# A change to a kernel

A Trainium2 kernel in Tile. Each change is traced through the code before it is run; then its result is given, and at the end why.

## The inputs

The reference program's inputs, by name, type and shape:

~~~text
x: float32 [4, 64, 64, 256]
L0_conv_in_w: float32 [256, 256]
L0_conv_in_b: float32 [256]
L0_conv_out_w: float32 [256, 256]
L0_conv_out_b: float32 [256]
L0_conv_off_w: float32 [256, 144]
L0_conv_off_b: float32 [144]
L0_conv_mask_w: float32 [256, 72]
L0_conv_mask_b: float32 [72]
L0_conv_dw_k: float32 [256, 1, 3, 3]
L0_conv_bn_g: float32 [256]
L0_conv_bn_b: float32 [256]
L0_conv_bn_m: float32 [256]
L0_conv_bn_v: float32 [256]
L1_attn_Wt: float32 [256, 32]
L1_attn_Wx: float32 [32, 256]
L1_attn_bh: float32 [32]
L1_attn_Wa: float32 [32, 1]
L1_attn_ba: float32 [1]
L1_ffn_attention_mask: float32 [8, 1, 1, 4096]
L1_ffn_wr: float32 [256, 1]
L1_ffn_br: float32 [1]
L1_ffn_w1: float32 [256, 1024]
L1_ffn_b1: float32 [1024]
L1_ffn_w2: float32 [1024, 256]
L1_ffn_b2: float32 [256]
~~~

## The kernel

This version passes the check below. Parts that the changes do not touch are left out, as marked.

~~~python
from contextlib import ExitStack, contextmanager
from types import SimpleNamespace
import concourse.bass as bass
import concourse.tile as tile
from concourse import mybir
from concourse._compat import with_exitstack
from concourse.masks import make_identity
F32 = mybir.dt.float32
I32 = mybir.dt.int32
AF = mybir.ActivationFunctionType
ALU = mybir.AluOpType
AX = mybir.AxisListType
PSUM = bass.MemoryType.PSUM
P = 128
NB, H, W, C = 4, 64, 64, 256
L = H * W
NT = L // P
# ... lines 18 to 20 left out
CG = C // G
GH = G // CC
PITCH = 66
MP = 68
NPOS = MP * MP
SLAB = 8
# ... lines 27 to 33 stand in the diff
PVB = 8
REACH = 40.0
KH = 2048
FF = 1024
NSEL = L // 2 - 1
NSORT = L // 2
@with_exitstack
def layers_kernel(ctx: ExitStack, tc: tile.TileContext, a, out: bass.AP):
# ... lines 42 to 46 left out
    def scratch(name, shape, dtype=F32):
        return [nc.dram_tensor(f"{name}{n}", shape, dtype, kind="Internal").ap() for n in range(NB)]
    xp_d = scratch("xp", [CC, P, MP * MP])
    tab_d = scratch("tab", [NPOS * G, 2 * CG])
# ... lines 51 to 53 left out
    t2_d = scratch("t2", [L, C])
    qf_d = scratch("qf", [P, 2, L])
    sort_d = scratch("sort", [L, C + 4])
    const = ctx.enter_context(tc.tile_pool(name="const", bufs=1))
# ... lines 58 to 66 left out
    ident = const.tile([P, P], F32, name="ident")
    make_identity(nc, ident)
    perm = const.tile([P, CG, GH], F32, name="perm")
    nc.vector.tensor_copy(perm, ident.rearrange("p (g e) -> p e g", g=GH))
    permf = perm.rearrange("p e g -> p (e g)")
    eps5 = const.tile([P, 1], F32, name="eps5")
    nc.vector.memset(eps5, 1e-5)
    one_c = const.tile([P, 1], F32, name="one_c")
    nc.vector.memset(one_c, 1.0)
    large = const.tile([P, NB], I32, name="large")
# ... lines 77 to 83 stand in the diff
    gi = const.tile([P, GP], F32, name="gi")
    with tc.tile_pool(name="iot", bufs=1) as iot:
        it = iot.tile([P, 3, GP], I32, name="it")
        nc.gpsimd.iota(it[:, 0], pattern=[[0, G], [1, 3], [0, 3]], base=0, channel_multiplier=0)
        nc.gpsimd.iota(it[:, 1], pattern=[[0, 3 * G], [1, 3]], base=0, channel_multiplier=0)
        nc.gpsimd.iota(it[:, 2], pattern=[[1, G], [0, K2]], base=G * (MP + 1), channel_multiplier=0)
        nc.vector.tensor_copy(txy, it[:, 0:2])
        nc.vector.tensor_copy(gi, it[:, 2])
    def inv_std(pool, var, n, tag):
        r = pool.tile([P, n], F32, tag=tag, name=tag)
        nc.scalar.activation(r, var, AF.Sqrt, bias=eps5)
        nc.vector.reciprocal(r, r)
        return r
    cb = ctx.enter_context(tc.tile_pool(name="cb", bufs=1))
# ... lines 98 to 110 left out
    nc.vector.tensor_scalar(bqk[U : 2 * U], bqk[U : 2 * U], -1.0, None, ALU.mult)
    nc.vector.tensor_scalar(wa2[U : 2 * U], wa2[U : 2 * U], -1.0, None, ALU.mult)
# ... lines 113 to 116 left out
    nc.vector.tensor_reduce(top, war, AX.X, ALU.add)
# ... lines 118 to 120 left out
    csel = cb.tile([P, 2], F32, name="csel")
    with tc.tile_pool(name="selp", bufs=1) as sp, tc.tile_pool(name="ps_c", bufs=2, space=PSUM) as ps_c:
# ... lines 123 to 130 left out
        for j in range(2):
            nc.vector.tensor_scalar(wqk[:, :, 2 * j + 1, :], wqk[:, :, 2 * j, :], -1.0, None, ALU.mult)
# ... lines 133 to 141 left out
        acc = sp.tile([P, P], F32, name="acc")
        for blk, (size, first, count) in enumerate(((5, 0, 4), (6, 20, 2))):
            nc.vector.tensor_scalar(grp[:, 0:1], fp[:, 1:2], float(first), None, ALU.subtract)
            nc.vector.memset(grp[:, 1:2], 0.0)
            for c in range(1, count):
                nc.vector.tensor_scalar(grp[:, 2:3], grp[:, 0:1], float(size * c), None, ALU.is_ge)
                nc.vector.tensor_add(grp[:, 1:2], grp[:, 1:2], grp[:, 2:3])
            nc.vector.scalar_tensor_tensor(
                grp[:, 2:3], grp[:, 1:2], -float(size), grp[:, 0:1], ALU.mult, ALU.add
            )
            nc.vector.memset(acc, 0.0)
            for b in range(size):
# ... lines 154 to 157 left out
                nc.vector.tensor_scalar(grp[:, 3:4], grp[:, 2:3], float(b), 2.0, ALU.is_equal, ALU.mult)
                nc.vector.tensor_scalar(bitf, bitf, fp[:, 0:1], grp[:, 3:4], ALU.is_equal, ALU.mult)
                nc.vector.tensor_add(acc, acc, bitf)
            nc.gpsimd.iota(bit, pattern=[[1, count], [0, P // count]], base=0, channel_multiplier=0)
            nc.vector.tensor_copy(bitf, bit)
            nc.vector.tensor_scalar(bitf, bitf, grp[:, 1:2], None, ALU.is_equal)
            nc.vector.tensor_mul(sel[:, blk], acc, bitf)
            pc = ps_c.tile([P, 1], F32, tag="pw", name="pc")
            nc.tensor.matmul(pc, sel[: 2 * U, blk], wa2[: 2 * U], start=True, stop=True)
            nc.vector.tensor_scalar(csel[:, blk : blk + 1], pc, 0.5, None, ALU.mult)
# ... lines 168 to 180 left out
    with tc.tile_pool(name="iot2", bufs=1) as iot:
# ... lines 182 to 184 left out
        nc.vector.tensor_copy(tok[:, :, 0], it)
        it3 = iot.tile([P, P], I32, name="it3")
        nc.gpsimd.iota(it3, pattern=[[1, P]], base=0, channel_multiplier=0)
        nc.vector.tensor_copy(slotr, it3)
        nc.gpsimd.iota(part, pattern=[[0, 1]], base=0, channel_multiplier=1)
        nc.vector.tensor_copy(spare, part)
# ... lines 191 to 197 stand in the diff
    @contextmanager
    def scope(*pools):
        with ExitStack() as st:
            for name, bufs, psum in pools:
                kw = {"space": PSUM} if psum else {}
                setattr(S, name, st.enter_context(tc.tile_pool(name=name, bufs=bufs, **kw)))
            yield
            for name, _, _ in pools:
                delattr(S, name)
    keep = tc.keep_in_program_order
    class Pinned:
        def __getattr__(self, name):
            op = getattr(nc.vector, name)
            return lambda *args, **kw: keep(op(*args, **kw))
    pinned = Pinned()
    def offsets_and_weights(images, slab, rows_bufs):
        ca = S.a_one
        inw = load_const(ca, "inw", [P, CC, C], a["L0_conv_in_w"].rearrange("(k p) f -> p k f", p=P))
        inwp = ca.tile([P, CC, CC, CG, GH], F32, name="inwp")
# ... lines 217 to 259 left out
        for tap in range(K2):
            nc.vector.tensor_scalar(diag[:, tap], ident, dwk[:, 1, tap : tap + 1], None, ALU.mult)
        def front(n):
# ... lines 263 to 268 left out
            for s in range(8):
# ... lines 270 to 283 left out
                yield
# ... lines 285 to 299 left out
            nc.vector.scalar_tensor_tensor(gm, gm, -1.0, gr, ALU.mult, ALU.mult)
# ... lines 301 to 306 left out
        for _ in front(images[0]):
            pass
        for at, n in enumerate(images):
            xn = xns.pop(n)
            after = front(images[at + 1]) if at + 1 < len(images) else iter(())
            tabw = tab_d[n].rearrange("(q g) c -> q (g c)", g=G)
            def projection(s):
# ... lines 314 to 331 left out
                for o in range(0, 16 * MP, P):
                    m = min(P, 16 * MP - o)
                    pt = S.a_t.tile([P, 2, CC, P], F32, tag="pt", name="ptc")
                    tb = S.a_ld.tile([P, CC, GH, 2, CG], F32, tag="tb", name="tb")
# ... lines 336 to 341 left out
            def convolution(s):
# ... lines 343 to 357 left out
                acc = x1[:, 0].rearrange("p (r w) -> p r w", w=W)
                for tap in range(K2):
                    src = xn[:, 0, r0 + tap // 3 : r0 + tap // 3 + 2 * slab, tap % 3 : tap % 3 + W]
                    if tap == 0:
                        nc.vector.tensor_scalar(acc, src, dwk[:, 0, 0:1], None, ALU.mult)
                    else:
                        nc.vector.scalar_tensor_tensor(acc, src, dwk[:, 0, tap : tap + 1], acc, ALU.mult, ALU.add)
                nc.scalar.activation(x1[:, 0], x1[:, 0], AF.Silu, bias=bnsh[:, 0:1], scale=bns[:, 0:1])
            def taps(s):
                x1 = x1s.pop(s)
                raw = S.a_wk.tile([P, slab, 3 * GP], F32, tag="raw", name="raw")
                for t in range(0, slab, 2):
# ... lines 370 to 376 left out
                    nc.vector.tensor_tensor(
                        raw[:, t : t + 2, :], po, omb.to_broadcast([P, 2, 3 * GP]), ALU.add
# ... lines 379 to 382 left out
                nc.vector.tensor_reduce(red, m3, AX.X, ALU.max)
# ... lines 384 to 386 left out
            def window(s):
                raw, m3, red, rbc = raws.pop(s)
                nc.vector.tensor_reduce(red, m3, AX.X, ALU.add)
                nc.vector.reciprocal(red, red)
                nc.vector.tensor_tensor(m3, m3, rbc, ALU.mult)
# ... lines 392 to 399 left out
                nc.vector.tensor_reduce(omax[:, n, s * slab : (s + 1) * slab], hat[:, 1], AX.X, ALU.max)
# ... lines 401 to 403 left out
                for ey in range(3):
                    my = S.a_w1p.tile([P, slab, GP], F32, tag="my", name="my", bufs=2)
                    nc.vector.tensor_mul(my, raw[:, :, 2 * GP :], hat[:, ey, :, GP:])
                    for ex in range(3):
                        mxy = S.a_w1p.tile([P, slab, GP], F32, tag="mxy", name="mxy", bufs=2)
                        nc.vector.tensor_mul(mxy, my, hat[:, ex, :, :GP])
                        blk = w5[:, :, ex : ex + 3, ey : ey + 3]
                        nc.vector.tensor_tensor(
                            blk, blk, mxy.rearrange("p t (g i j) -> p (t g) i j", i=3, j=3), ALU.add
# ... lines 413 to 425 left out
            for s in range(ns):
# ... lines 427 to 432 left out
                for _ in range(8 // ns):
                    next(after, None)
            for _ in after:
                pass
    def positions(fl, vec):
# ... lines 438 to 440 left out
        before = [S.two.tile([P, NT], F32, tag=f"bf{i}", name=f"bf{i}") for i in range(2)]
# ... lines 442 to 451 left out
    def list_tokens(n):
        while bank_taken():
            yield
        fl = S.two.tile([P, NT], F32, tag="fl", name="fl")
# ... lines 456 to 458 left out
        nc.vector.tensor_scalar(sl, sl, 1.0, None, ALU.add)
        nc.vector.tensor_mul(sl, sl, fl)
        nc.vector.tensor_scalar(sl, sl, -1.0, None, ALU.add)
        pl = S.ps_m.tile([P, 2], F32, tag="pm", name="pl")
        for i in range(NT):
            oh = S.sb.tile([P, P], F32, tag="oh", name="oh")
            nc.vector.tensor_scalar(oh, slotr, sl[:, i : i + 1], None, ALU.is_equal)
            nc.tensor.matmul(pl, oh, tok[:, i, :], start=(i == 0), stop=(i == NT - 1))
        ls = S.two.tile([P, 2], F32, tag="ls", name="ls")
# ... lines 468 to 473 left out
    def exact_rows(n, uf, out_rows):
# ... lines 475 to 480 left out
        nc.vector.tensor_scalar(rf, rf, float(n * L), None, ALU.add)
# ... lines 482 to 488 left out
            out=rw, out_offset=None, in_=raw_d[n],
            in_offset=bass.IndirectOffsetOnAxis(ap=ri[:, 0:1], axis=0),
        )
        xr = S.sb.tile([P, C], F32, tag="xr", name="xre")
        nc.gpsimd.indirect_dma_start(
# ... lines 494 to 505 stand in the diff
        nc.vector.tensor_copy(ti, pos)
        nc.vector.tensor_copy(fl, ti)
        nc.vector.tensor_tensor(gt, fl, pos, ALU.is_gt)
        nc.vector.tensor_sub(fl, fl, gt)
        nc.vector.tensor_sub(pos, pos, fl)
        nc.vector.scalar_tensor_tensor(gt[:, 0], fl[:, 1], float(MP), fl[:, 0], ALU.mult, ALU.add)
# ... lines 512 to 517 stand in the diff
        for dy in range(2):
            nc.vector.tensor_mul(wg[:, :, dy, 1], fl[:, dy], pos[:, 0])
            nc.vector.tensor_sub(wg[:, :, dy, 0], fl[:, dy], wg[:, :, dy, 1])
        so = S.dn.tile([P, G, CG], F32, tag="so", name="so")
        for g in range(G):
            ga = S.dn.tile([P, K2, 2, 2, CG], F32, tag="ga", name="ga")
            for s in range(K2):
                for dy in range(2):
                    keep(nc.gpsimd.indirect_dma_start(
                        out=ga[:, s, dy].rearrange("p c e -> p (c e)"), out_offset=None, in_=tab_d[n],
                        in_offset=bass.IndirectOffsetOnAxis(
                            ap=ti[:, dy, g * K2 + s : g * K2 + s + 1], axis=0
# ... lines 530 to 544 stand in the diff
        pt = S.ps_m.tile([P, CC, P], F32, tag="pm", name="pso")
        sof = so.rearrange("p g e -> p (g e)")
        for k in range(CC):
# ... lines 548 to 553 stand in the diff
        tt = S.dn.tile([P, C], F32, tag="tte", name="tte")
        nc.vector.tensor_add(tt, xr, outb)
        nc.vector.tensor_add(tt, pm, tt)
        out_rows.append((ui, tt))
    def put_rows(n, ui, tt):
        nc.gpsimd.indirect_dma_start(
# ... lines 560 to 565 stand in the diff
        single = exact_rows(n, uf, exact)
        for c in range(L // CH):
            ac = S.dn.tile([P, CC, CH], F32, tag="ac", name="ac", bufs=min(depth, 2))
            for f in range(CC):
                xs = S.dn.tile([P, CH // W + 4, MP], F32, tag="xs2", name="xs2", bufs=min(depth, 2))
                o = c * (CH // W) * MP
                nc.sync.dma_start(
                    out=xs.rearrange("p r w -> p (r w)"), in_=xp_d[n][f, :, o : o + (CH // W + 4) * MP]
                )
                for d in range(ND):
                    wb = S.dn.tile([P, CH], F32, tag="wb", name="wb", bufs=2 * depth)
                    nc.sync.dma_start(
                        out=wb, in_=wt_d[n][f, d : GH * ND : ND, c * CH : (c + 1) * CH].partition_broadcast(CG)
                    )
                    src = xs[:, d % WIN : d % WIN + CH // W, d // WIN : d // WIN + W]
                    if d == 0:
                        pr = ac[:, f, :]
                    else:
                        prt = S.dn.tile([P, CH], F32, tag="prd", name="prd", bufs=min(depth, 2))
                        pr = prt
                    keep(nc.vector.tensor_tensor(
# ... lines 587 to 602 stand in the diff
                nc.sync.dma_start(out=xr, in_=x_d[n, g * P : (g + 2) * P].rearrange("(t p) c -> p t c", p=P))
                pm = S.ps_m.tile([P, 2, C], F32, tag="pm", name="pmo")
                for j in range(2):
                    for k in range(CC):
                        nc.tensor.matmul(
# ... lines 608 to 624 stand in the diff
            ("smp", 2, 0), ("two", 2, 0), ("sb", 2, 0), ("dn", 1, 0), ("ps_t", 1, 1), ("ps_m", 1, 1)
        ):
            cur = S.two.tile([P, 1], F32, tag="cur", name="cur")
            nc.vector.tensor_copy(cur, part)
            with tc.For_i(0, NT, 1):
                exact = []
                for _ in exact_rows(n, cur, exact):
                    pass
                put_rows(n, *exact[0])
                nc.vector.tensor_scalar(cur, cur, float(P), None, ALU.add)
    def normalise(v, mv):
        r = inv_std(S.two, mv[:, :, 1], NT, "lnr")
        for i in range(NT):
            nc.vector.tensor_scalar(
                v[:, i, :C], v[:, i, :C], mv[:, i, 0:1], r[:, i : i + 1], ALU.subtract, ALU.mult
            )
    def row_stats(mv, row, vec=nc.vector):
# ... lines 642 to 651 stand in the diff
                out=v[:, 4 * s : 4 * s + 4, :C],
                in_=src[s * 512 : (s + 1) * 512].rearrange("(t p) c -> p t c", p=P),
            )
    def transpose4(dst, src, vec=nc.vector):
        pt = S.ps_d.tile([P, CC, 512], F32, tag="d", name="ptt")
        for k in range(CC):
# ... lines 658 to 660 left out
    def attention_prep(n, v, kf, vec):
        nc.gpsimd.memset(v[:, :, C:], 1.0)
        load_tokens(v, t_d[n])
        yield
        mv = S.two.tile([P, NT, 2], F32, tag="mv", name="mv1")
        for i in range(NT):
            row_stats(mv[:, i, :], v[:, i, :C], vec)
            if i % 4 == 3:
                yield
        r = inv_std(S.two, mv[:, :, 1], NT, "lnr")
        nm = S.two.tile([P, NT], F32, tag="lnm", name="lnm")
        vec.scalar_tensor_tensor(nm, mv[:, :, 0], -1.0, r, ALU.mult, ALU.mult)
        for i in range(NT):
            nc.scalar.activation(v[:, i, :C], v[:, i, :C], AF.Identity, bias=nm[:, i : i + 1], scale=r[:, i : i + 1])
        yield
        least = S.two.tile([P, 8], F32, tag="least", name="least")
        pqs, mms, pks = {}, {}, {}
        def units(s):
            vT = S.rp.tile([P, CC, 512], F32, tag="r", name="vT")
# ... lines 680 to 686 left out
        def below_zero(s):
            mms[s] = S.sb.tile([P, 512], F32, tag="mm", name="mm", bufs=1)
            vec.tensor_scalar(mms[s], pqs.pop(s), bqk, 0.0, ALU.add, ALU.min)
        def products(s):
            o = slice(s * 512, (s + 1) * 512)
            mm = mms.pop(s)
            half = slice(2 * U, 4 * U)
            pk = S.ps_d.tile([P, 2, 512], F32, tag="d", name="pk")
            for blk in range(2):
                nc.tensor.matmul(pk[:, blk, :], sel[half, blk, :], mm[half], start=True, stop=True)
            nc.scalar.activation(kf[:, :, o], pk, AF.Exp)
            pks[s] = pk
            half = slice(0, 2 * U)
            pf = S.ps_d.tile([P, 2, 512], F32, tag="d", name="pf")
            for blk in range(2):
                nc.tensor.matmul(pf[:, blk, :], sel[half, blk, :], mm[half], start=True, stop=True)
            qe = S.rp.tile([P, 2, 512], F32, tag="r", name="qe")
# ... lines 704 to 707 left out
        for s in range(8):
            if s < 7:
                units(s + 1)
            yield
            products(s)
            vec.tensor_reduce(least[:, s : s + 1], pks.pop(s).rearrange("p b q -> p (b q)"), AX.X, ALU.min)
            yield
            if s < 7:
                below_zero(s + 1)
            yield
        ls = S.two.tile([P, 1], F32, tag="lsm", name="lsm")
        vec.tensor_reduce(ls, least, AX.X, ALU.min)
        pl = S.ps_n.tile([1, P], F32, tag="n", name="plm")
        nc.tensor.matmul(pl, ls, ident, start=True, stop=True)
        lo = S.two.tile([1, 2], F32, tag="lo", name="lo")
        vec.tensor_reduce(lo[:, 0:1], pl, AX.X, ALU.min)
        vec.tensor_scalar(lo[:, 0:1], lo[:, 0:1], -REACH, None, ALU.is_lt)
# ... lines 725 to 731 stand in the diff
            qf = S.qp.tile([P, 2, 512], F32, tag="qf", name="qf")
# ... lines 733 to 739 stand in the diff
                return [(0, slice(U * g, U * (g + 1))) for g in (2 * pair, 2 * pair + 1)]
            return [(1, slice(2 * U * g, 2 * U * (g + 1))) for g in range(2)]
        def below_line(b, pair):
            q, kt = divmod(b, NT)
            d = S.ps_d.tile([P, 2, 512], F32, tag="d", name="d")
            for j, (blk, g) in enumerate(parts(pair)):
                keep(nc.tensor.matmul(
                    d[:, j, :], kf[g, blk, rows(kt)], qs[q][0][g, blk, :], start=True, stop=True
                ))
            return d
        def above_line(b, pair):
            q, kt = divmod(b, NT)
            ns = []
            for j, (blk, g) in enumerate(parts(pair)):
                nn = S.ps_n.tile([P, 512], F32, tag="n", name="nn")
                keep(nc.tensor.matmul(nn, kf[g, blk, rows(kt)], qs[q][1][g, blk, :], start=True, stop=True))
                ns.append(nn)
# ... lines 757 to 763 stand in the diff
                pend.extend((b - PVB + 1, j, h) for j in range(4) for h in range(2))
        def gather_values():
            if not pend:
                return
            b0, j, h = pend.pop(0)
            q, k0 = divmod(b0, NT)
            if h == 0:
                pv_t = S.ps_m.tile([P, C + 1], F32, tag="pm", name="pv")
                acc["pv"] = pv_t
            pv = acc["pv"]
            hp = PVB // 2
            for i in range(h * hp, (h + 1) * hp):
                keep(nc.tensor.matmul(
                    pv, ets[b0 + i][:, rows(j)], v[:, k0 + i, :], start=(i == 0), stop=(i == PVB - 1)
                ))
            S.bank = False
            if h == 1:
# ... lines 781 to 786 stand in the diff
            if j == 0 and k0 == 0:
                ac_t = S.ap.tile([P, 4, C + 1], F32, tag="acv", name="acv")
                acc["sum"] = ac_t
            ac = acc["sum"]
            if k0 == 0:
                keep(nc.vector.tensor_copy(ac[:, j, :], pv))
            else:
# ... lines 794 to 812 stand in the diff
            elif op[0] == "N":
                ns[b, p] = above_line(b, p - 1)
            elif op[0] == "L":
                rs[b, p] = S.rp.tile([P, 2, 512], F32, tag="r", name="r")
                keep(nc.scalar.activation(rs[b, p], ds.pop((b, p)), AF.Ln))
            elif op[0] == "E":
                keep(nc.scalar.activation(rs[b, p], rs[b, p], AF.Exp, scale=-1.0))
            elif op[0] == "m":
                quotient(rs[b, p], ns[b, p], "ab".index(op[2]))
            elif op == "s12":
                keep(nc.gpsimd.tensor_tensor(rs[b, 1], rs[b, 1], rs[b, 2], ALU.add))
            elif op == "s3a":
                keep(nc.gpsimd.tensor_tensor(rs[b, 1][:, 0], rs[b, 1][:, 0], rs[b, 3][:, 0], ALU.add))
            elif op == "s3b":
                keep(nc.vector.tensor_add(rs[b, 1][:, 1], rs[b, 1][:, 1], rs[b, 3][:, 1]))
            elif op == "sum":
                et = S.ep.tile([P, 512], F32, tag="et", name="et")
                keep(nc.vector.tensor_add(et, rs[b, 1][:, 0], rs[b, 1][:, 1]))
                ets[b] = et
            elif op == "W":
                weigh(b)
            elif op == "V":
                gather_values()
            elif op == "out":
# ... lines 837 to 845 stand in the diff
            [("m1a", 1), ("m1b", 1), ("m2a", 1), ("side", 0), ("s3b", 2), ("again", 1), ("m2b", 1), ("sum", 2),
             ("m3a", 1), ("m3b", 1), ("out", 3)],
            [("s12", 1), ("s3a", 1)],
        ]
        needs = {
            "L": ["D{p}"], "E": ["L{p}"], "m": ["E{p}", "N{p}"], "s12": ["m1a", "m1b", "m2a", "m2b"],
# ... lines 852 to 860 left out
        lanes = [[] for _ in order]
        done = set()
        def ready(op, b):
            p = op[1:2]
            for need in needs.get(op, needs.get(op[0], [])):
# ... lines 866 to 871 left out
        for step in range(nb + 4):
            if step < nb and step % NT == NT // 2 and step // NT + 1 < NQ:
                queries(step // NT + 1)
            for lane, ops in zip(lanes, order):
                lane.extend((op, step - lag) for op, lag in ops if 0 <= step - lag < nb)
            while True:
                went = False
                for lane in lanes:
                    while lane and ready(*lane[0]):
                        op, b = lane.pop(0)
                        emit(op, b)
                        done.add((op, b))
                        if op[0] in rings:
                            used[op[0]].append((op, b))
                        went = True
# ... lines 887 to 893 stand in the diff
            for _ in side:
                pass
    def attention_any(n):
        num = nc.values_load(wide[0:1, n : n + 1], min_val=0, max_val=2)
        with tc.If(num > 0), scope(
            ("one", 1, 0), ("two", 2, 0), ("sb", 2, 0), ("thp", 4, 0), ("ps_a", 1, 1), ("ps_d", 1, 1), ("ps_m", 2, 1)
        ):
            wt4 = S.one.tile([P, CC, 4, U], F32, name="wt4")
            wx4 = S.one.tile([P, CC, 4, U], F32, name="wx4")
            bh4 = S.one.tile([P, 1], F32, name="bh4")
            wa4 = S.one.tile([P, 1], F32, name="wa4")
            for j in range(4):
                b = slice(U * j, U * (j + 1))
# ... lines 907 to 910 left out
            wsel = S.one.tile([P, 8, U], F32, name="wsel")
# ... lines 912 to 917 left out
            nc.vector.tensor_scalar(wsel, wsel, wa4, None, ALU.mult)
            v = S.one.tile([P, NT, C], F32, name="va")
            load_tokens(v, t_d[n])
            mv = S.two.tile([P, NT, 2], F32, tag="mv", name="mva")
            for i in range(NT):
                row_stats(mv[:, i, :], v[:, i, :])
            normalise(v, mv)
            kT = S.one.tile([P, L], F32, name="kT")
            for s in range(8):
                vT = S.two.tile([P, CC, 512], F32, tag="vT", name="vTa")
# ... lines 928 to 935 left out
            al = S.one.tile([P, L], F32, name="al")
            cur = S.one.tile([P, 1], F32, name="cura")
            nc.vector.tensor_copy(cur, part)
            with tc.For_i(0, NT, 1):
                ui = S.two.tile([P, 1], I32, tag="uia", name="uia")
                nc.vector.tensor_copy(ui, cur)
                nc.vector.tensor_scalar(cur, cur, float(P), None, ALU.add)
                tr = S.sb.tile([P, C], F32, tag="tra", name="tra")
                nc.gpsimd.indirect_dma_start(
                    out=tr, out_offset=None, in_=t_d[n][:L], in_offset=bass.IndirectOffsetOnAxis(ap=ui, axis=0)
                )
                m1 = S.two.tile([P, 2], F32, tag="m1", name="m1")
                row_stats(m1, tr)
                r1 = inv_std(S.two, m1[:, 1:2], 1, "r1")
                vq = S.sb.tile([P, C], F32, tag="vq", name="vq")
                nc.vector.tensor_scalar(vq, tr, m1[:, 0:1], r1, ALU.subtract, ALU.mult)
                pt = S.ps_m.tile([P, CC, P], F32, tag="pm", name="pta")
                for k in range(CC):
                    nc.tensor.transpose(pt[:, k, :], vq[:, rows(k)], ident)
                vqT = S.sb.tile([P, CC, P], F32, tag="vqT", name="vqT")
# ... lines 956 to 962 left out
                qb = S.sb.tile([P, U], F32, tag="qb", name="qb")
                pq4 = pq.rearrange("p (i j) -> p j i", j=4)
                for j in range(4):
                    b = slice(U * j, U * (j + 1))
                    nc.vector.tensor_scalar(qb[b], pq4[b, j, :], bh4[b], None, ALU.add)
                mx = S.sb.tile([P, 8], F32, tag="mx", name="mx")
                for h in range(L // KH):
# ... lines 970 to 982 left out
                    for c in range(4):
                        o = h * KH + c * 512
                        nc.vector.tensor_scalar(
                            al[:, o : o + 512], pa[c], ba, None, ALU.add, ALU.max,
                            accum_out=mx[:, 4 * h + c : 4 * h + c + 1],
                        )
                nm = S.sb.tile([P, 1], F32, tag="nm", name="nm")
                nc.vector.tensor_reduce(nm, mx, AX.X, ALU.max, negate=True)
                es = S.sb.tile([P, 1], F32, tag="es", name="esa")
                nc.scalar.activation(al, al, AF.Exp, bias=nm, accum_out=es)
                nc.vector.reciprocal(es, es)
                pv = S.ps_a.tile([P, C], F32, tag="pa0", name="pva")
                for b in range(8):
                    pt = S.ps_m.tile([P, 4, P], F32, tag="pm", name="pe")
                    for c in range(4):
                        nc.tensor.transpose(pt[:, c, :], al[:, rows(4 * b + c)], ident)
                    eT = S.sb.tile([P, 4, P], F32, tag="eT", name="eT")
# ... lines 1000 to 1004 left out
                        )
                t2 = S.sb.tile([P, C], F32, tag="t2a", name="t2a")
                nc.vector.scalar_tensor_tensor(t2, pv, es, tr, ALU.mult, ALU.add)
                nc.gpsimd.indirect_dma_start(
                    out=t2_d[n], out_offset=bass.IndirectOffsetOnAxis(ap=ui, axis=0), in_=t2, in_offset=None
# ... lines 1010 to 1016 stand in the diff
            pc = S.ps_m.tile([P, n], F32, tag="pm", name="pcn")
            nc.tensor.matmul(pc, ones, part, start=True, stop=True)
            return pc
        part = S.two.tile([P, 15], F32, tag="kp", name="kpart")
        vec.tensor_scalar(junk[:, 0, :], wa, 0.0, None, ALU.is_ge, ALU.add, accum_out=part[:, 0:1])
        sg = S.one.tile([P, 3], F32, name="ksg")
        vec.tensor_scalar(sg[:, 0:1], total(part[:, 0:1], 1), float(NSEL), None, ALU.is_lt)
        vec.tensor_scalar(sg[:, 1:2], sg[:, 0:1], float(L + 1 - 2 * NSEL), float(NSEL), ALU.mult, ALU.add)
        vec.tensor_scalar(sg[:, 2:3], sg[:, 0:1], -2.0, 1.0, ALU.mult, ALU.add)
        x = S.one.tile([P, 1, NT], F32, name="kx")
        vec.tensor_scalar(x[:, 0, :], wa, sg[:, 2:3], None, ALU.mult)
        th = S.one.tile([P, 1], I32, name="kth")
        vec.memset(th, 0)
        for shift in range(28, -1, -4):
            m = 7 if shift == 28 else 15
            cand = S.two.tile([P, 15, 1], I32, tag="kc", name="kcand")
# ... lines 1033 to 1037 left out
            part = S.two.tile([P, 15], F32, tag="kp", name="kpart")
            vec.tensor_reduce(part[:, :m], junk[:, :m], AX.X, ALU.add)
            fl = S.two.tile([P, 15], F32, tag="kf", name="kflag")
            dg = S.two.tile([P, 1], F32, tag="kd", name="kdigit")
            vec.tensor_scalar(
                fl[:, :m], total(part[:, :m], m), sg[:, 1:2], None, ALU.is_ge, ALU.add, accum_out=dg
            )
            di = S.two.tile([P, 1], I32, tag="ki", name="kdi")
            vec.tensor_scalar(di, dg, float(1 << shift), None, ALU.mult)
            vec.tensor_tensor(th, th, di, ALU.bitwise_or)
            yield
        res = S.one.tile([P, 1], F32, name="kres")
        vec.tensor_scalar(res, th.bitcast(F32), sg[:, 2:3], None, ALU.mult)
        return res
    def feed_forward(n, vec):
        v = S.one.tile([P, NT, C + 4], F32, tag="big", name="v2")
        load_tokens(v, t2_d[n])
        w1 = load_const(S.one, "w1", [P, CC, FF], a["L1_ffn_w1"].rearrange("(k p) f -> p k f", p=P))
# ... lines 1056 to 1061 stand in the diff
        sw = S.one.tile([P, 1], F32, name="sumwr")
        vec.tensor_reduce(sw, wr, AX.X, ALU.add)
        wa = S.one.tile([P, NT], F32, name="wa")
        part2 = S.one.tile([P, NT], F32, name="part2")
        vec.tensor_scalar(part2, nm, sw, br, ALU.mult, ALU.add)
        vec.tensor_mul(wa, tdot, r)
        vec.tensor_add(wa, wa, part2)
        r1 = S.one.tile([P, NT], F32, name="r1f")
        vec.tensor_scalar(r1, r, 1.0, None, ALU.add)
        for c, src in enumerate((r, nm, wa, tok[:, :, 0])):
            vec.tensor_copy(v[:, :, C + c], src)
        th = yield from kth_largest(wa, vec)
        gt = S.one.tile([P, NT], F32, name="gtf")
        eq = S.one.tile([P, NT], F32, name="eqf")
        cg = S.one.tile([P, 1], F32, name="cgf")
        vec.tensor_scalar(gt, wa, th, None, ALU.is_gt, ALU.add, accum_out=cg)
# ... lines 1078 to 1080 left out
        need = S.one.tile([P, 1], F32, name="need")
        vec.tensor_scalar(need, pg, -1.0, float(NSEL), ALU.mult, ALU.add)
        sl, _ = positions(eq, vec)
        vec.scalar_tensor_tensor(eq, sl, need, eq, ALU.is_lt, ALU.mult)
        vec.tensor_add(gt, gt, eq)
        sl, _ = positions(gt, vec)
        other = S.one.tile([P, NT], F32, name="otherf")
        vec.scalar_tensor_tensor(other, tok[:, :, 0], float(NSEL), sl, ALU.add, ALU.subtract)
# ... lines 1089 to 1091 left out
        ri = S.one.tile([P, NT], I32, name="rif")
# ... lines 1093 to 1095 left out
        for i in range(NT):
# ... lines 1097 to 1100 left out
            for other in put:
                tc.declare_no_dep(ins.ins, other, reason="disjoint rows")
            put.append(ins.ins)
        yield
        for i in range(NT):
            if i % 2 == 0:
                base = S.sb.tile([P, 2, C], F32, tag="base", name="base", bufs=3)
            nc.scalar.activation(
                base[:, i % 2, :], v[:, i, :C], AF.Identity, bias=nm[:, i : i + 1], scale=r1[:, i : i + 1]
            )
            if i % 2 == 1:
                nc.scalar.dma_start(
# ... lines 1113 to 1129 stand in the diff
                )
            xT = S.row.tile([P, CC, 512], F32, tag="vT", name="xT")
            transpose4(xT, vs, vec)
            nc.gpsimd.tensor_tensor(vs, vs, xs[:, :, :C], ALU.add)
            for t in range(4):
# ... lines 1135 to 1147 stand in the diff
                    nc.tensor.matmul(
                        py, hT[:, f, rows(t)], w2[:, f, :], start=(f == 0), stop=(f == FF // P - 1)
                    )
                vec.scalar_tensor_tensor(
                    vs[:, t, :], py, xs[:, t, C + 2 : C + 3], vs[:, t, :], ALU.mult, ALU.add
                )
                m = min(P, NSEL - s * 512 - t * P)
                nc.gpsimd.indirect_dma_start(
# ... lines 1156 to 1163 stand in the diff
    ):
        offsets_and_weights(range(NB), SLAB, 2)
    with scope(("one", 1, 0)):
        zm = S.one.tile([P, 2 * G * 2 * CG], F32, name="zm")
        nc.gpsimd.memset(zm, 0.0)
        for n in range(NB):
# ... lines 1170 to 1176 left out
    with scope(("smp", 2, 0), ("two", 2, 0), ("sb", 2, 0), ("dn", 1, 0), ("ps_m", 2, 1)):
        for _ in sample_image(0, 6):
            pass
    sample_any(0)
    for n in range(NB):
        with scope(("att", 1, 0), ("smp", 2, 0), ("dn", 1, 0)):
            v = S.att.tile([P, NT, C + 1], F32, name="v")
            kf = S.att.tile([P, 2, L], F32, name="kf")
# ... lines 1185 to 1199 stand in the diff
                    for _ in rest:
                        pass
            S.gather = True
            with scope(
# ... lines 1204 to 1210 stand in the diff
    with scope(("one", 1, 0), ("two", 2, 0), ("sb", 3, 0), ("row", 2, 0), ("ps_d", 2, 1), ("ps_m", 4, 1)):
        for _ in feed_forward(NB - 1, nc.vector):
            pass
_INS = [
    "x", "L0_conv_in_w", "L0_conv_in_b", "L0_conv_out_w", "L0_conv_out_b", "L0_conv_off_w",
    "L0_conv_off_b", "L0_conv_mask_w", "L0_conv_mask_b", "L0_conv_dw_k", "L0_conv_bn_g",
# ... lines 1217 to 1220 left out
_OUTS = [((NB, H, W, C), "float32")]
def kernel(**inputs):
# ... lines 1223 to 1236 left out
    for i, (shape, dtype) in enumerate(_OUTS):
        dt = _mybir.dt.from_np(_np.dtype(dtype))
        outs.append(nc.dram_tensor(f"out_{i}_dram", shape, dt, kind="ExternalOutput").ap())
# ... lines 1240 to 1243 left out
~~~

## The check

Each version is built for the chip and then run in the instruction-level simulator with its race detector on. The run must end, and the outputs must be finite and agree with the reference within bounds. A version can fail by a data race, a semaphore race, a deadlock, NaN or inf, wrong values, a read of memory that it has not written, or a refusal by the build. The simulator fills memory that was never written with NaN and refuses most reads of bytes that still belong to an earlier tile. Tile gives a tile its slot at its first write; tiles of one tag take their slots in the order in which the code first writes them, while other ready work may be reordered; a deadlock over slots is found when the kernel is built.

## Change 1, to the kernel above

~~~diff
--- before.py
+++ after.py
@@ -27,7 +27,7 @@
 WIN = 5
 ND = WIN * WIN
 CH = 1024
-STEPS = 412
+STEPS = 440
 U = 32
 QB = 512
 NQ = L // QB
@@ -77,7 +77,6 @@
     wide = const.tile([1, NB], I32, name="wide")
     omax = const.tile([P, NB, NT], F32, name="omax")
     tmv = const.tile([P, NT, 2], F32, name="tmv")
-    tdot = const.tile([P, NT], F32, name="tdot")
     wr = load_rows(const, "wr", a["L1_ffn_wr"].rearrange("d o -> (d o)"))
     br = load_rows(const, "br", a["L1_ffn_br"])
     txy = const.tile([P, 2, GP], F32, name="txy")
@@ -191,7 +190,7 @@
         nc.vector.tensor_scalar(spare, spare, float(L), None, ALU.add)
     def rows(i):
         return slice(i * P, (i + 1) * P)
-    S = SimpleNamespace(bank=True, wants=False, gather=True)
+    S = SimpleNamespace(bank=True, wants=False, gather=True, left=0)
     def bank_taken():
         S.wants = not S.bank
         return S.wants
@@ -494,12 +493,14 @@
             out=xr, out_offset=None, in_=x_rows,
             in_offset=bass.IndirectOffsetOnAxis(ap=ri[:, 1:2], axis=0),
         )
+        yield True
         pos = S.dn.tile([P, 2, GP], F32, tag="pos", name="pos")
         for o in range(2):
             nc.vector.scalar_tensor_tensor(
                 pos[:, o], rw[:, o * GP : (o + 1) * GP], hw[:, o : o + 1], txy[:, o], ALU.add, ALU.add
             )
         nc.vector.tensor_scalar(pos, pos, 0.0, 65.0, ALU.max, ALU.min)
+        yield True
         ti = S.dn.tile([P, 2, GP], I32, tag="tii", name="tii")
         fl = S.dn.tile([P, 2, GP], F32, tag="flo", name="flo")
         gt = S.dn.tile([P, 2, GP], F32, tag="gtt", name="gtt")
@@ -512,6 +513,7 @@
         nc.vector.scalar_tensor_tensor(gt[:, 0], gt[:, 0], float(G), gi, ALU.mult, ALU.add)
         nc.vector.tensor_scalar(gt[:, 1], gt[:, 0], float(G * MP), None, ALU.add)
         nc.vector.tensor_copy(ti, gt)
+        yield True
         wg = S.dn.tile([P, GP, 2, 2], F32, tag="wg", name="wg")
         nc.vector.tensor_mul(fl[:, 1], rw[:, 2 * GP :], pos[:, 1])
         nc.vector.tensor_sub(fl[:, 0], rw[:, 2 * GP :], fl[:, 1])
@@ -530,15 +532,16 @@
                         ),
                     ))
                 yield
-            for _ in range(2):
-                yield
+            yield
+            yield True
             gf = ga.rearrange("p s r c e -> p (s r c) e")
             wv = wg[:, g * K2 : (g + 1) * K2].rearrange("p s r (c o) -> p (s r c) o", o=1)
             keep(nc.vector.tensor_tensor(gf, gf, wv.to_broadcast([P, 4 * K2, CG]), ALU.mult))
-            keep(nc.vector.tensor_reduce(
-                so[:, g : g + 1, :].rearrange("p g e -> p (g e)"),
-                ga.rearrange("p s r c e -> p e (s r c)"), AX.X, ALU.add,
-            ))
+            for e in (slice(0, CG // 2), slice(CG // 2, CG)):
+                yield True
+                keep(nc.vector.tensor_reduce(
+                    so[:, g, e], ga[..., e].rearrange("p s r c e -> p e (s r c)"), AX.X, ALU.add,
+                ))
             yield
         while bank_taken():
             yield
@@ -548,6 +551,9 @@
             nc.tensor.transpose(pt[:, k, :], sof[:, k * P : (k + 1) * P], ident)
         sT = S.dn.tile([P, CC, P], F32, tag="sT", name="sT")
         nc.vector.tensor_copy(sT, pt)
+        yield True
+        while bank_taken():
+            yield True
         pm = S.ps_m.tile([P, C], F32, tag="pm", name="pme")
         for k in range(CC):
             nc.tensor.matmul(pm, sT[:, k, :], outw[:, k, :], start=(k == 0), stop=(k == CC - 1))
@@ -560,6 +566,7 @@
             out=t_d[n], out_offset=bass.IndirectOffsetOnAxis(ap=ui, axis=0), in_=tt, in_offset=None
         )
     def sample_image(n, depth=1):
+        S.left = STEPS
         uf = yield from list_tokens(n)
         yield
         exact = []
@@ -587,16 +594,19 @@
                         pr.rearrange("p (r w) -> p r w", w=W), src, wb.rearrange("p (r w) -> p r w", w=W),
                         ALU.mult,
                     ))
-                    if S.gather:
-                        next(single, None)
+                    S.left -= 1
+                    own = S.gather and next(single, None)
                     yield
                     if d > 0:
                         keep(nc.vector.tensor_add(ac[:, f, :], ac[:, f, :], pr))
+                        S.left -= 1
+                        yield
+                    while own:
+                        own = next(single, None)
+                        S.left -= 1
                         yield
             for i in range(0, CH // P, 2):
                 while bank_taken():
-                    if S.gather:
-                        next(single, None)
                     yield
                 g = c * (CH // P) + i
                 xr = S.sb.tile([P, 2, C], F32, tag="xr", name="xr")
@@ -608,17 +618,20 @@
                             pm[:, j, :], ac[:, k, rows(i + j)], outwp[:, k, :],
                             start=(k == 0), stop=(k == CC - 1),
                         )
-                keep(nc.vector.tensor_add(
+                keep(nc.gpsimd.tensor_add(
                     xr, xr, outb.rearrange("p (o c) -> p o c", o=1).to_broadcast([P, 2, C])
                 ))
                 nc.vector.tensor_add(xr, pm, xr)
                 nc.sync.dma_start(
                     out=t_d[n][g * P : (g + 2) * P].rearrange("(t p) c -> p t c", p=P), in_=xr
                 )
+                S.left -= 1
                 yield
         for _ in single:
+            S.left -= 1
             yield
         put_rows(n, *exact[0])
+        S.left = 0
     def sample_any(n):
         num = nc.values_load(large[0:1, n : n + 1], min_val=0, max_val=L)
         with tc.If(num > P), scope(
@@ -642,10 +655,6 @@
         st = S.sb.tile([P, 6], F32, tag="st", name="st2")
         vec.bn_stats(st, row)
         vec.bn_aggr(mv, st)
-    def weight_sums(i, row):
-        row_stats(tmv[:, i, :], row)
-        pr = S.sb.tile([P, C], F32, tag="tr", name="pr")
-        nc.vector.scalar_tensor_tensor(pr, row, 1.0, wr, ALU.mult, ALU.mult, accum_out=tdot[:, i : i + 1])
     def load_tokens(v, src):
         for s in range(8):
             nc.sync.dma_start(
@@ -725,7 +734,7 @@
         vec.tensor_scalar(lo[:, 1:2], top[0:1], REACH, None, ALU.is_gt)
         vec.tensor_add(lo[:, 0:1], lo[:, 0:1], lo[:, 1:2])
         vec.tensor_copy(wide[:, n : n + 1], lo[:, 0:1])
-    def attention(n, v, kf, beside, steps):
+    def attention(n, v, kf, beside):
         keep(nc.scalar.preload_act_table_set("natural_log_exp_and_others"))
         qs = {}
         def queries(q):
@@ -733,7 +742,7 @@
             nc.sync.dma_start(out=qf, in_=qf_d[n][:, :, q * QB : (q + 1) * QB])
             qn = S.qp.tile([P, 2, 512], F32, tag="qn", name="qn")
             for blk in range(2):
-                nc.vector.tensor_scalar(qn[:, blk, :], qf[:, blk, :], csel[:, blk : blk + 1], None, ALU.mult)
+                keep(nc.gpsimd.tensor_scalar(qn[:, blk, :], qf[:, blk, :], csel[:, blk : blk + 1], None, ALU.mult))
             qs[q] = qf, qn
         def parts(pair):
             if pair < 2:
@@ -757,7 +766,7 @@
             return ns
         def quotient(r, ns, j):
             keep(nc.vector.tensor_tensor(r[:, j, :], ns[j], r[:, j, :], ALU.mult))
-        ets, acc, pend, due = {}, {}, [], []
+        ets, acc, pend, due, rest = {}, {}, [], [], []
         def weigh(b):
             keep(nc.scalar.activation(ets[b], ets[b], AF.Exp, bias=nshift))
             if b % PVB == PVB - 1:
@@ -781,6 +790,8 @@
                 due.append((q, k0, j, pv))
         def hand_over():
             if not due:
+                if rest:
+                    rest.pop(0)()
                 return
             q, k0, j, pv = due.pop(0)
             S.bank = True
@@ -794,19 +805,22 @@
                 keep(nc.vector.tensor_add(ac[:, j, :], ac[:, j, :], pv))
             if k0 == NT - PVB:
                 i = 4 * q + j
-                es = S.sb.tile([P, 1], F32, tag="es", name="es")
-                nc.vector.reciprocal(es, ac[:, j, C:])
-                tr = S.sb.tile([P, C], F32, tag="tr", name="tr")
+                tr = S.sb.tile([P, C], F32, tag="tr", name="tr", bufs=4)
                 nc.sync.dma_start(out=tr, in_=t_d[n][rows(i)])
-                t2 = S.sb.tile([P, C], F32, tag="tt", name="t2")
-                nc.vector.scalar_tensor_tensor(t2, ac[:, j, :C], es, tr, ALU.mult, ALU.add)
-                nc.sync.dma_start(out=t2_d[n][rows(i)], in_=t2)
-                weight_sums(i, t2)
+                t2 = S.sb.tile([P, C], F32, tag="tt", name="t2", bufs=4)
+                def divide():
+                    es = S.sb.tile([P, 1], F32, tag="es", name="es")
+                    keep(nc.vector.reciprocal(es, ac[:, j, C:]))
+                    keep(nc.vector.scalar_tensor_tensor(t2, ac[:, j, :C], es, tr, ALU.mult, ALU.add))
+                    nc.sync.dma_start(out=t2_d[n][rows(i)], in_=t2)
+                rest.append(divide)
+                rest.append(lambda: row_stats(tmv[:, i, :], t2, pinned))
         queries(0)
         nb = NQ * NT
-        second = min(max(steps - nb, 0), nb)
+        second = 0.0
         rs, ds, ns = {}, {}, {}
         def emit(op, b):
+            nonlocal second
             p = int(op[1]) if op[1:2].isdigit() else 0
             if op[0] == "D":
                 ds[b, p] = below_line(b, p - 1)
@@ -837,9 +851,14 @@
                 hand_over()
                 if S.bank and S.wants:
                     emit("side", b)
-            elif op == "side" or op == "again" and (b + 1) * second // nb > b * second // nb:
+            elif op == "side":
                 for side in beside:
                     next(side, None)
+            elif op == "again":
+                second += max(S.left / max(nb - 6 - b, 1) - 1, 0)
+                if second >= 1:
+                    second = min(second - 1, 1)
+                    emit("side", b)
         order = [
             [("L2", 0), ("L1", 0), ("E2", 0), ("E1", 0), ("L3", 0), ("E3", 0), ("W", 2)],
             [("D2", 0), ("N1", 1), ("N2", 1), ("D1", 0), ("V", 3), ("N3", 1), ("D3", 0)],
@@ -887,7 +906,7 @@
                 if not went:
                     break
         assert not any(lanes)
-        while pend or due:
+        while pend or due or rest:
             hand_over()
             gather_values()
         for side in beside:
@@ -1010,7 +1029,7 @@
                 )
             load_tokens(v, t2_d[n])
             for i in range(NT):
-                weight_sums(i, v[:, i, :])
+                row_stats(tmv[:, i, :], v[:, i, :])
     def kth_largest(wa, vec):
         junk = S.one.tile([P, 15, NT], F32, name="kjunk")
         def total(part, n):
@@ -1056,6 +1075,12 @@
         w2 = load_const(S.one, "w2", [P, FF // P, C], a["L1_ffn_w2"].rearrange("(k p) f -> p k f", p=P))
         b1 = load_columns(S.one, "b1", a["L1_ffn_b1"])
         b2 = load_rows(S.one, "b2", a["L1_ffn_b2"])
+        tdot = S.one.tile([P, NT], F32, name="tdot")
+        for i in range(NT):
+            pr = S.sb.tile([P, C], F32, tag="tte", name="pr")
+            vec.scalar_tensor_tensor(pr, v[:, i, :C], 1.0, wr, ALU.mult, ALU.mult, accum_out=tdot[:, i : i + 1])
+            if i % 8 == 7:
+                yield
         r = inv_std(S.one, tmv[:, :, 1], NT, "lnr2")
         nm = S.one.tile([P, NT], F32, name="nmf")
         vec.scalar_tensor_tensor(nm, tmv[:, :, 0], -1.0, r, ALU.mult, ALU.mult)
@@ -1113,17 +1138,22 @@
                     out=out_d[n, (i - 1) * P : (i + 1) * P].rearrange("(t p) c -> p t c", p=P), in_=base
                 )
         yield
-        hT2 = S.one.tile([P, 2, FF // P, 512], F32, tag="big", name="hT")
-        for s in range(NSORT // 512):
-            xs = S.row.tile([P, 4, C + 4], F32, tag="xs", name="xs")
-            get = nc.gpsimd.dma_start(
+        big = S.one.tile([P, NT * (C + 4)], F32, tag="big", name="big")
+        nh, nx, nv = FF // P * 512, 4 * (C + 4), 4 * C
+        hT = big[:, :nh].rearrange("p (f q) -> p f q", q=512)
+        held = {}
+        def chunk(s):
+            o = nh + s % 2 * nx
+            xs = big[:, o : o + nx].rearrange("p (t c) -> p t c", t=4)
+            o = nh + 2 * nx + s % 2 * nv
+            vs = big[:, o : o + nv].rearrange("p (t c) -> p t c", t=4)
+            get = nc.sync.dma_start(
                 out=xs, in_=sort_d[n][s * 512 : (s + 1) * 512].rearrange("(t p) c -> p t c", p=P)
             )
             for ins in put:
                 tc.add_manual_dep(get.ins, ins.name, sync, reason="rows in order")
             si = S.two.tile([P, 4], I32, tag="si", name="si")
             vec.tensor_scalar(si, xs[:, :, C + 3], float(n * L), None, ALU.add)
-            vs = S.row.tile([P, 4, C], F32, tag="vs", name="vs")
             for t in range(4):
                 nc.scalar.activation(
                     vs[:, t, :], xs[:, t, :C], AF.Identity, bias=xs[:, t, C + 1 : C + 2], scale=xs[:, t, C : C + 1]
@@ -1135,13 +1165,17 @@
                 vec.scalar_tensor_tensor(
                     vs[:, t, :], b2, xs[:, t, C + 2 : C + 3], vs[:, t, :], ALU.mult, ALU.add
                 )
-            yield
-            hT = hT2[:, s % 2]
+            held[s] = xs, vs, si, xT
+        chunk(0)
+        yield
+        for s in range(NSORT // 512):
+            xs, vs, si, xT = held.pop(s)
             for f in range(FF // P):
                 ph = S.ps_m.tile([P, 512], F32, tag="pm", name="ph")
                 for k in range(CC):
                     nc.tensor.matmul(ph, w1[:, k, rows(f)], xT[:, k, :], start=(k == 0), stop=(k == CC - 1))
                 nc.scalar.activation(hT[:, f, :], ph, AF.Gelu_apprx_tanh, bias=b1[:, f, :])
+            yield
             for t in range(4):
                 py = S.ps_m.tile([P, C], F32, tag="pm", name="py")
                 for f in range(FF // P):
@@ -1156,8 +1190,9 @@
                     out=out_rows, out_offset=bass.IndirectOffsetOnAxis(ap=si[:m, t : t + 1], axis=0),
                     in_=vs[:m, t, :], in_offset=None,
                 )
-                if t < 3:
-                    yield
+                if t == 1 and s + 1 < NSORT // 512:
+                    chunk(s + 1)
+                yield
     with scope(
         ("a_one", 1, 0), ("a_xn", 2, 0), ("a_ld", 3, 0), ("a_wk", 2, 0), ("a_w1p", 1, 0), ("a_sm", 2, 0),
         ("a_t", 4, 1), ("a_m", 4, 1),
@@ -1185,15 +1220,18 @@
             sampling = sample_image(n + 1) if n + 1 < NB else iter(())
             S.gather = False
             with scope(
-                ("one", 1, 0), ("two", 2, 0), ("sb", 2, 0), ("row", 1, 0), ("rp", 3, 0),
+                ("one", 1, 0), ("two", 2, 0), ("sb", 2, 0), ("row", 2, 0), ("rp", 3, 0),
                 ("ps_d", 2, 1), ("ps_n", 1, 1), ("ps_m", 3, 1),
             ):
                 main = feed_forward(n - 1, pinned) if n else iter(())
                 prep = attention_prep(n, v, kf, pinned)
                 if n:
-                    turns = "ommm" + "mo" * 5 + "moooo" + "mss" + "oss" * 12 + "m" + ("ossss" * 3 + "msss" * 4) * 4
+                    turns = (
+                        "mo" + "m" * 5 + "mo" * 6 + "m" + "ooo" + "s" + "oss" * 2 + "m" + "oss" * 7 + "m" + "oss" * 3
+                        + ("m" + "ossss" * 3 + "msss" * 4) * 4
+                    )
                 else:
-                    turns = "o" * 10 + "ss" + "os" * 24
+                    turns = "o" * 10 + "s" + "os" * 24
                 for turn in turns:
                     next({"m": main, "o": prep, "s": sampling}[turn], None)
                 for rest in (main, prep):
@@ -1204,7 +1242,7 @@
                 ("two", 2, 0), ("sb", 2, 0), ("rp", 6, 0), ("qp", 2, 0),
                 ("ep", 2 * PVB + 1, 0), ("ap", 1, 0), ("ps_d", 2, 1), ("ps_n", 3, 1), ("ps_m", 1, 1),
             ):
-                attention(n, v, kf, [sampling], STEPS - turns.count("s") if n + 1 < NB else 0)
+                attention(n, v, kf, [sampling])
         attention_any(n)
         if n + 1 < NB:
             sample_any(n + 1)
~~~

### Trace

1. Hunks in order.
- STEPS 412 to 440; `tdot` leaves `const`; `S.left` is added.
- `exact_rows`: `yield True` marks, the reduce split into two halves of CG, a second bank wait before `pme` (tag `pm`).
- `sample_image`: counts `S.left`, drains `own`; the bias add on `xr` moves to GpSimd.
- `weight_sums` removed; `attention` loses `steps`.
- `queries`: the `qn` scaling moves to GpSimd.
- `hand_over`: `divide` and `row_stats` become closures in `rest`, run later; tags `tr` and `tt` get bufs=4; `acv` in pool `ap` is untouched.
- "again" is paced by `S.left`; the final drain also waits on `rest`.
- `attention_any`: `row_stats` into `tmv`.
- `feed_forward`: computes `tdot`, and carves hT, xs and vs out of one `big` tile; `chunk(s)` runs ahead.
- Scopes: `row` gets 2 bufs; the turns strings change.

2. `tdot`: who writes it before the read? `tdot = S.one.tile(...)` is followed by 32 `accum_out=tdot[:, i : i + 1]` writes, and `vec.tensor_mul(wa, tdot, r)` comes after them. All 32 columns are covered. `v` is loaded first from `t2_d`, whose writes in `attention` are in `divide` of the previous image; the drain `while pend or due or rest` traces those before attention ends. Closed.

3. `big`: bounds. FF // P * 512 = 4096, nx = 4*260 = 1040, nv = 1024. Top offset 4096 + 2080 + 2048 = 8224 against NT*260 = 8320 elements. It fits, and has the byte size of `v2`, which shares the tag. All printed accesses of `v2` in the function (sorting scatters, base activations) are traced before the first write to `big`, so the single slot can be released. In the chunk trips, s=0 uses half 0; chunk(1) runs after t=1 of s=0 and writes half 1; chunk(2) runs in s=1 and writes half 0, whose readers in s=0 are all traced earlier. `held` has exactly one entry when popped, up to s=3, where `s + 1 < 4` stops the call. Closed.

4. `exact_rows` and `own`. `own = S.gather and next(single, None)` gives False, None or True; True leads to more `next` calls, each followed by a `yield`, so the attention side can release the bank while `bank_taken()` yields True. In the split reduce, `so[:, g, e]` is [P, CG/2] and the rearranged input is [P, CG/2, 36], reduced on X: shapes agree, and both halves are written before `sof` is read. Closed.

5. GpSimd operands. `xr` and `outb` are SBUF tiles; the add that reads `pm` in PSUM remains on `nc.vector`. `qf`, `qn` and `csel` come from SBUF pools. The Trainium skill's PSUM page says GpSimd can touch no PSUM; none of these does. Closed.

6. Closures. `i`, `j`, `ac`, `tr`, `t2` are locals of one `hand_over` call, so a later call cannot rebind them. `t2` is first written in `divide`; its `row_stats` is queued right after. There are four `tr` loads per q and four bufs. That part holds.

7. What of `ac`, which `divide` still reads? It is `S.ap.tile([P, 4, C + 1], F32, tag="acv")`, and the scope has `("ap", 1, 0)`: one slot. A new `acv` is taken when `j == 0 and k0 == 0`, with first write `keep(nc.vector.tensor_copy(ac[:, j, :], pv))`. Formerly the reciprocal and the division were traced inside the same call as the last add, so all reads of the old `acv` preceded that write. The question is whether every `divide` of query block q now runs before the first `hand_over` of q+1.

8. Rates. `weigh` adds 8 entries to `pend` per 8 blocks (4 j, 2 h). "V" appears once per block and `gather_values` pops one entry; only h == 1 appends to `due`. "out" appears once per block and calls `hand_over` once. Hence `due` is popped on every other call, and only the remaining calls reach `if rest: rest.pop(0)()`. In 8 calls: 4 due pops, 4 rest pops.

9. Last group of q=0, k0 = 24 = NT - PVB. Each of its due pops appends two closures: d (divide) and s (statistics).
- call t: due j=0; rest = d0, s0.
- t+1: runs d0.
- t+2: due j=1; rest = s0, d1, s1.
- t+3: runs s0.
- t+4: due j=2; rest = d1, s1, d2, s2.
- t+5: runs d1.
- t+6: due j=3; rest = s1, d2, s2, d3, s3.
- t+7: runs s1; left: d2, s2, d3, s3.
- t+8: due j=0, k0=0, q=1: new `acv`, kept tensor_copy into it.
- t+9: runs d2, which reads `ac[:, 2, C:]` and `ac[:, 2, :C]` of the old `acv`.
- t+13: runs d3, likewise.
Is there a gap between groups that would add rest calls? Blocks 31 and 39 feed `pend` 8 blocks apart and V takes exactly 8 in that time. The `needs` entries for V and out are left out; a shift of one call would advance only s1 to d2, and d3, two places further, would still be late. "side" does not call `hand_over`.

10. Consequence. The copy at t+8 is the first write of the new `acv`, so it must obtain the only slot of the tag. That slot is released after all accessors of the old tile, including d2 and d3. Their instructions, `keep(nc.vector.reciprocal(es, ac[:, j, C:]))` and the kept `scalar_tensor_tensor`, run on the same engine and are held by `keep` in program order behind the copy. So the copy waits for d2 and d3, and they wait for the copy. Could reordering save it? Both sides carry `keep`, so the divisions cannot be moved ahead. NQ = 4096/512 = 8, so this transition is reached already in image 0, at the first q change.

11. Could it instead come out as a stale read? The slot is not handed over while a traced reader of the old tile is outstanding, so the old bytes are never overwritten early; the cycle is met while the schedule is built, before any simulation.

12. The remaining places. `second` is a float under `nonlocal`, and `max(nb - 6 - b, 1)` prevents division by zero; with `S.left` at 0 for the last image nothing is emitted by "again". `tmv` for image n is written during its attention and read in the next `feed_forward`. No further fault is found there.

13. Weighing. The `acv` cycle follows from the printed call order, and is certain for d3 on every schedule that respects `keep`. The `big` reuse, the moved GpSimd operands and `tdot` all close. The forecast is a deadlock over the single `acv` slot, found by the build.

Verdict before the run: it deadlocks (chance of passing: 6 in 100).

### Result

The version deadlocked.

~~~text
DeadlockException: Deadlock detected!
Tile xr_11011 (needed by I-11012, InstDMACopy from kernel.py::613) is waiting for a slot of tag 'xr' (without tag= or offset=, a tile's tag is its name) of pool 'sb' (bufs=2); all of that tag's slots are held by xr_10803, xr_10907.
Tile xs2_11155 (needed by I-11156, InstDMACopy from kernel.py::579) is waiting for a slot of tag 'xs2' (without tag= or offset=, a tile's tag is its name) of pool 'dn' (bufs=1); all of that tag's slots are held by xs2_8882.
Tile qf_12273 (needed by I-12274, InstDMACopy from kernel.py::742) is waiting for a slot of tag 'qf' (without tag= or offset=, a tile's tag is its name) of pool 'qp' (bufs=2); all of that tag's slots are held by qf_10469, qf_8696.
Tile ga_10502 (needed by I-10505, InstDMACopy from kernel.py::528) is waiting for a slot of tag 'ga' (without tag= or offset=, a tile's tag is its name) of pool 'dn' (bufs=1); all of that tag's slots are held by ga_9599.
Tile tr_11794 (needed by I-11795, InstDMACopy from kernel.py::809) is waiting for a slot of tag 'tr' (without tag= or offset=, a tile's tag is its name) of pool 'sb' (bufs=4); all of that tag's slots are held by tr_10021, tr_10143, tr_11567, tr_11682.
Tile wb_10560 (needed by I-10561, InstDMACopy from kernel.py::584) is waiting for a slot of tag 'wb' (without tag= or offset=, a tile's tag is its name) of pool 'dn' (bufs=2); all of that tag's slots are held by wb_10340, wb_10498.
Tile acv_10258 (needed by I-10259, InstTensorCopy from kernel.py::803) is waiting for a slot of tag 'acv' (without tag= or offset=, a tile's tag is its name) of pool 'ap' (bufs=1); all of that tag's slots are held by acv_8480.
Tile nn_10278 (needed by I-10279, InstMatmult from kernel.py::764) is waiting for a slot of tag 'n' of pool 'ps_n' (bufs=3); all of that tag's slots are held by nn_10268, nn_10270, nn_10276.
If the tiles on a line above must be live at the same time, raise bufs= for their tag or give some of them another tag.
[cut]
~~~

## Trying a fix

Steps 7 to 10 found it: acv_10258, needed by the copy I-10259, waits on acv_8480 in pool ap (bufs=1). Deferred divisions also hold tr_10021 and tr_10143. The repair empties rest before taking the new tile, adding no slot and relying on no call count.

~~~diff
--- before.py
+++ after.py
@@ -797,4 +797,6 @@
             S.bank = True
             if j == 0 and k0 == 0:
+                while rest:
+                    rest.pop(0)()
                 ac_t = S.ap.tile([P, 4, C + 1], F32, tag="acv", name="acv")
                 acc["sum"] = ac_t
~~~

Every remaining divide is now traced before the copy that first writes the next acv, so the old tile can be released and the tr tiles return too. The closures take no PSUM tile, and no SBUF is added. The other waits in the printed part of the message look like consequences. The remaining risk is a second fault hidden by this one, in the sampling interleave or the reused big tile, and the message is cut. Chance of passing: 83 in 100.

The patched version passed the check.

The pass confirms that emptying `rest` before the new `acv` removes the deadlock and that no second fault stops the check; it was not run on a chip. The patch cures the order. At each change of query block it gives up the deferral of the last two divisions and their statistics, though only the divisions read `ac`. Queueing divisions ahead of statistics, or `("ap", 2, 0)` if the space allows, are other places.

## Why change 1 failed

The deciding rule is the slot rule given with the check: a tile gets its slot at its first write, and with `bufs=1` that waits for the last access to the old tile. The code adds `keep`, which pins the late divisions behind that write. Previously each division was traced in the same `hand_over` call as the last add, and so before the next block's first copy.

On a chip. The build stops while the instructions are being ordered, so no program exists and nothing reaches a chip.

The trace in hindsight. The forecast was right. Step 9 decided it: after eight calls d2, s2, d3, s3 remain, and the next call writes the new `acv`; step 10 adds the two `keep` chains. Recounted, the four due and four rest pops, the eight query blocks and the 8224 of 8320 elements all agree. Step 9 left open whether the omitted `needs` entries could shift a call; the result settles that no shift saved the order. The patched version changes only when the entries of `rest` are traced, and it passed with the hunks of steps 2 to 5 in place, though no run tested those hunks alone.

To carry over. When a change moves reads of a tile into a deferred queue, find the first write that will need its slot (with `bufs=1`, that of the next tile of the tag), count the pops before it, and check whether `keep` or another dependency holds the late reads behind that write.
